# A change to a kernel

A Trainium2 kernel in raw Bass. Each change is traced through the code before it is run; then its result is given, and at the end why.

## The inputs

The reference program's inputs, by name, type and shape:

~~~text
x: float32 [12500, 256]
src: int32 [200000]
dst: int32 [200000]
edge_weight: float32 [200000]
L0_gnn_W: float32 [256, 256]
L0_gnn_b: float32 [256]
L0_gnn_W1: float32 [256, 256]
L0_gnn_b1: float32 [256]
L0_gnn_W2: float32 [256, 256]
L0_gnn_b2: float32 [256]
L0_mix_w_qkv: float32 [256, 768]
L0_mix_b_qkv: float32 [768]
L0_mix_kln_g: float32 [32]
L0_mix_kln_b: float32 [32]
L0_mix_vln_g: float32 [32]
L0_mix_vln_b: float32 [32]
L0_mix_w1: float32 [256, 256]
L0_mix_b1: float32 [256]
L0_mix_w2: float32 [256, 256]
L0_mix_b2: float32 [256]
L0_ffn_gamma: float32 [256]
L0_ffn_beta: float32 [256]
L0_ffn_Wr: float32 [256, 8]
L0_ffn_br: float32 [8]
L0_ffn_W1: float32 [8, 256, 512]
L0_ffn_b1: float32 [8, 512]
L0_ffn_W2: float32 [8, 512, 256]
L0_ffn_b2: float32 [8, 256]
~~~

## The kernel

This version passes the check below. Parts that the changes do not touch are left out, as marked.

~~~python
from contextlib import ExitStack
import concourse.bass as bass
from concourse import mybir
P = 128
N_NODES, D, N_EDGES = 12500, 256, 200000
HEADS, HEADC = 8, 32
N_EXPERTS, HIDDEN = 8, 512
EPS = 1e-5
DC = D // P
HC = HIDDEN // P
BLOCKS = -(-N_NODES // P)
assert BLOCKS % 2 == 0
NODES = BLOCKS * P
PAIRS = BLOCKS // 2
EDGE_COLS = BLOCKS * 16
assert EDGE_COLS * P >= N_EDGES
STEP_TILES = 16
STEPS = 104
TILES = STEPS * STEP_TILES
TILES_USED = N_EDGES // P + BLOCKS
assert TILES >= TILES_USED
FIRST_PAIR = 56
assert all(STEP_TILES * min(FIRST_PAIR + i, STEPS) * BLOCKS >= 2 * (i + 1) * TILES_USED for i in range(PAIRS))
DST_BITS = 14
SPARE = 6
assert ((1 << DST_BITS) - NODES) % (SPARE * P) == 0 and NODES < 1 << DST_BITS and SPARE * D <= TILES
GRANULE_BITS = 3
# ... lines 28 to 34 stand in the diff
PIECES = 6
SAME = 8192.0
GROUP_MASK = 7 << GRANULE_BITS
assert GROUPS_OUT <= 8
NOWHERE = 1 << 17
RANK_COLS = 512 // BLOCKS
RANK_BANKS = -(-LOT // RANK_COLS)
assert LOTS * LOT == EDGE_COLS and LOTS % 4 == 0 and GROUPS_OUT * GRANULE * P < SAME and SLOTS_OUT % 2 == 0
assert PIECES * SLOTS_OUT <= 512 and RANK_BANKS <= 6 and TILES * P < GRANULE * NOWHERE // 2 and LOTS <= P // 2
assert NODES <= 1 << DST_BITS
BANKS_BY_ACT = 3
SIDES = 2
SIDE = LOT // SIDES
assert SIDE * SIDES == LOT
RING = 4
BIAS_PIECES = 3
# ... lines 51 to 55 left out
PARTS = (70, 28)
# ... lines 57 to 60 left out
GROUPS = len(PARTS) * N_EXPERTS
# ... lines 62 to 76 left out
TAIL = 4
BACK_CHUNKS, TAIL_CHUNKS = PARTS[0] // BACK, PARTS[1] // TAIL
assert BACK_CHUNKS * BACK == PARTS[0] and TAIL_CHUNKS * TAIL == PARTS[1] and BACK_CHUNKS % 2 == 0
F32, I32, BF16 = mybir.dt.float32, mybir.dt.int32, mybir.dt.bfloat16
# ... lines 81 to 83 left out
def start_after(eng, sem, count):
    if not isinstance(count, int) or count > 0:
        eng.wait_ge(sem, count)
class Shared:
    pass
def gps_layer(nc, A, out):
    with ExitStack() as whole:
# ... lines 91 to 93 left out
        def sem(name):
            k.sems.append(nc.alloc_semaphore(name=name))
            return k.sems[-1]
# ... lines 97 to 100 left out
        k.sem, k.phase_done = sem, phase_done
        k.sb = lambda name, shape, dt=F32, ctx=whole: ctx.enter_context(nc.sbuf_tensor(name, shape, dt))
        k.ps = lambda name, shape, ctx: ctx.enter_context(nc.psum_tensor(name, shape, F32))
# ... lines 104 to 108 left out
        k.place_dram = nc.dram_tensor("place_dram", [2, LOTS, BLOCKS], BF16).ap()
# ... lines 110 to 175 left out
def sort_phases(k, ctx):
# ... lines 177 to 179 left out
    def lent(columns, dt=F32):
        s.taken += columns
        assert s.taken <= BLOCKS * D
        return room[:, s.taken - columns:s.taken].bitcast(dt)
    s.lent = lent
    s.block2 = lent(EDGE_COLS, BF16).rearrange("p (n two) -> p n two", two=2)
    s.pieces = lent(PIECES * EDGE_COLS // 2, BF16).rearrange("p (v n) -> p v n", v=PIECES)
    s.counts = lent(LOTS * BLOCKS // 2, BF16).rearrange("p (k b) -> p k b", b=BLOCKS)
    s.before = lent(LOT * P // 2, BF16).rearrange("p (c e) -> p c e", e=P)
    s.same = lent(LOT * BLOCKS, BF16).rearrange("p (u c b) -> p u c b", u=2, b=BLOCKS)
    s.step_diff = lent(LOTS * 4 // 2, BF16).rearrange("p (k j) -> p k j", j=4)
    s.not_yet = lent(LOTS)
    s.granule = lent(GROUPS_OUT * P)
# ... lines 193 to 198 stand in the diff
    sort_edges(k, s)
    k.phase_done()
def same_block(dve, s, buf, lot):
    return dve.tensor_tensor(
        s.same[:, buf, :, :].rearrange("p c (b two) -> p c b two", two=2),
        s.iota_b[:, 0:BLOCKS].rearrange("p (b two) -> p b two", two=2).unsqueeze(1).to_broadcast([P, LOT, BLOCKS // 2, 2]),
        s.block2[:, bass.ds(lot * LOT, LOT), :].unsqueeze(2).to_broadcast([P, LOT, BLOCKS // 2, 2]), ALU.is_equal)
def setup(k, s):
    nc, A = k.nc, k.A
    with ExitStack() as ctx:
        sb = lambda name, shape, dt=F32: k.sb(name, shape, dt, ctx)
        lent = s.lent
        s.taken = s.scratch_from
        src, dst, block_i, tmp_i = (lent(EDGE_COLS, I32) for _ in range(4))
        ew = lent(EDGE_COLS)
# ... lines 214 to 228 left out
        granule_i = sb("granule_i", [P, GROUPS_OUT * P], I32)
        granule_col_i = sb("granule_col_i", [P, GROUPS_OUT], I32)
        row_i = sb("row_i", [P, 1], I32)
# ... lines 232 to 239 stand in the diff
        ahead_i = sb("ahead_i", [P, LOTS], I32)
        odd_i = sb("odd_i", [P, LOTS], I32)
        quarter_i = sb("quarter_i", [P, LOTS], I32)
# ... lines 243 to 249 left out
        tiles_v = sb("tiles_v", [P, 2])
# ... lines 251 to 276 left out
        ps_cnt = [k.ps(f"ps_cnt{r}", [P, 512], ctx) for r in range(4)]
        psW = k.ps("psW", [P, 2, 512], ctx)
        psO = k.ps("psO", [P, 512], ctx)
        psC = k.ps("psC", [P, 512], ctx)
# ... lines 281 to 296 stand in the diff
        with nc.Block() as block:
            @block.sync
            def _(sp):
                sp.dma_start(src, A["src"]).then_inc(src_in, 16)
# ... lines 301 to 312 left out
                for at in (*range(0, FIRST_FIELD, SPARE), *range(FIRST_FIELD + BLOCKS, ROW_STEP, SPARE)):
                    sp.dma_start(padded[:, at:at + SPARE, :], spare).then_inc(zeroed, 16)
                for at in range(NODES, 1 << DST_BITS, SPARE * P):
                    sp.dma_start(k.table[at:at + SPARE * P, :].rearrange("(t p) d -> p t d", p=P), spare).then_inc(zeroed, 16)
                sp.wait_ge(rows_cast, 1)
# ... lines 318 to 325 stand in the diff
                sp.dma_start(k.places[:, :], k.places_dram.rearrange("(o b) t -> o (b t)", o=1)).then_inc(places_in, 16)
                sp.wait_ge(places_in, 16)
                sp.wait_ge(place_in, 16)
                sp.wait_ge(zeroed, 144 + 16 * len(range(NODES, 1 << DST_BITS, SPARE * P)))
            @block.scalar
            def _(act):
                with nc.allow_non_contiguous_dma(reason="columns of a few hundred words"):
# ... lines 333 to 342 left out
                                          v.rearrange("(e o) -> e o", o=1)).then_inc(small_in, 16)
                    for c in range(DC):
                        for h in range(HEADS_PER_CHUNK):
# ... lines 346 to 357 stand in the diff
                act.wait_ge(folded, 1)
                act.activation(k.gcn_w[:, :, :], psO[:, :].rearrange("p (c n) -> p c n", c=DC),
                               ACT.Copy).then_inc(fold_copied, 1)
                act.wait_ge(turned_done, 1)
                act.activation(place_rows[:, :, :],
                               ps_cnt[3][0:LOTS, 0:2 * P].rearrange("p (j b) -> p j b", j=2)[:, :, 0:BLOCKS],
                               ACT.Copy).then_inc(rows_cast, 1)
            @block.gpsimd
            def _(pool):
                pool.iota(iota_i[:, :], pattern=[[1, P]], base=0, channel_multiplier=0).then_inc(iota_made, 1)
                pool.iota(step_tile_i[:, :], pattern=[[1, STEP_TILES]], base=0,
                          channel_multiplier=STEP_TILES).then_inc(iota_made, 1)
                pool.iota(row_i[:, :], pattern=[[0, 1]], base=-2, channel_multiplier=1).then_inc(iota_made, 1)
# ... lines 371 to 376 stand in the diff
                pool.memset(tri[:, :], 1.0).then_inc(consts_made, 1)
                pool.memset(differ[:, :], 0.0).then_inc(consts_made, 1)
# ... lines 379 to 381 left out
                pool.affine_select(out=k.ident[:, :], in_=k.ident[:, :], compare_op=ALU.not_equal, fill=1.0,
                                   base=0, pattern=[[-1, P]], channel_multiplier=1).then_inc(diag_made, 1)
                pool.affine_select(out=tri[:, :], in_=tri[:, :], compare_op=ALU.is_gt, fill=0.0,
                                   base=0, pattern=[[1, P]], channel_multiplier=-1).then_inc(diag_made, 1)
                pool.affine_select(out=k.valid[:, :], in_=k.valid[:, :], compare_op=ALU.is_ge, fill=0.0,
                                   base=N_NODES - 1, pattern=[[-P, BLOCKS]],
                                   channel_multiplier=-1).then_inc(diag_made, 1)
                pool.affine_select(out=differ[:, :], in_=differ[:, :], compare_op=ALU.not_equal, fill=1.0,
                                   base=0, pattern=[[-1, P]], channel_multiplier=1).then_inc(diag_made, 1)
# ... lines 391 to 415 stand in the diff
                dve.tensor_copy(s.granule_col, granule_col_i[:, :]).then_inc(const_cast, 1)
                dve.tensor_copy(row[:, :], row_i[:, :]).then_inc(const_cast, 1)
# ... lines 418 to 430 stand in the diff
                dve.tensor_scalar(tmp_i, src, P - 1, 14, ALU.bitwise_and, ALU.logical_shift_left).then_inc(piece_done, 1)
                dve.wait_ge(piece_done, 1)
                dve.tensor_copy(s.pieces[:, 0, :], tmp_i).then_inc(piece_done, 1)
                dve.tensor_scalar(block_i, dst, (P - 1) << 7, None, ALU.bitwise_and).then_inc(piece_done, 1)
                dve.wait_ge(piece_done, 3)
                dve.tensor_copy(s.pieces[:, 1, :], block_i).then_inc(piece_done, 1)
                dve.tensor_scalar(tmp_i, dst, P - 1, None, ALU.bitwise_and).then_inc(piece_done, 1)
                dve.wait_ge(piece_done, 5)
                dve.tensor_copy(s.pieces[:, 2, :], tmp_i).then_inc(piece_done, 1)
# ... lines 440 to 447 stand in the diff
                dve.tensor_tensor(ahead[:, :], upto[:, :], total[:, :], ALU.subtract).then_inc(offs, 1)
                dve.tensor_scalar(edges_i[:, :], upto[:, LOTS - 1:LOTS], float(P - 1), None, ALU.add).then_inc(offs, 1)
                dve.wait_ge(offs, 4)
                dve.tensor_copy(ahead_i[:, :], ahead[:, :]).then_inc(offs, 1)
                dve.tensor_scalar(tiles_i[:, :], edges_i[:, :], 7, None, ALU.arith_shift_right).then_inc(offs, 1)
                dve.wait_ge(offs, 6)
                dve.tensor_scalar(odd_i[:, :], ahead_i[:, :], GRANULE - 1, None, ALU.bitwise_and).then_inc(offs, 1)
                dve.tensor_scalar(quarter_i[:, :], ahead_i[:, :], GRANULE_BITS, None, ALU.arith_shift_right).then_inc(offs, 1)
                dve.tensor_scalar(tiles[:, :], tiles_i[:, :], 1.0, None, ALU.max).then_inc(offs, 1)
                dve.wait_ge(offs, 9)
                dve.tensor_tensor(run_i[:, :], odd_i[:, :], total[:, :], ALU.add).then_inc(offs, 1)
                dve.tensor_scalar(tiles_v[:, 0:1], tiles[:, :], is_block[:, :], None, ALU.mult).then_inc(offs, 1)
                dve.scalar_tensor_tensor(out=key_part[:, :], in0=nowhere[:, :], scalar=2048.0 / NOWHERE, in1=tiles[:, :],
                                         op0=ALU.mult, op1=ALU.add).then_inc(rank_step, 1)
                dve.wait_ge(rank_step, 2)
                dve.scalar_tensor_tensor(out=key[:, :], in0=key_part[:, :], scalar=float(P), in1=row[:, :],
                                         op0=ALU.mult, op1=ALU.add).then_inc(rank_step, 1)
                dve.wait_ge(rank_step, 3)
                dve.tensor_scalar(key_diag[:, :], k.ident[:, :], key[:, :], None, ALU.mult).then_inc(rank_step, 1)
                dve.wait_ge(offs, 11)
                dve.tensor_scalar(run3_i[:, :], run_i[:, :], float(GRANULE - 1), None, ALU.add).then_inc(offs, 1)
                dve.wait_ge(offs, 12)
                dve.tensor_scalar(run4_i[:, :], run3_i[:, :], GRANULE_BITS, None, ALU.arith_shift_right).then_inc(offs, 1)
# ... lines 471 to 473 left out
                dve.tensor_scalar(smaller[:, :], psC[:, 3 * P:4 * P], key[:, :], None, ALU.is_gt).then_inc(rank_step, 1)
                dve.tensor_tensor(rest, ew, s.pieces[:, 3, :], ALU.subtract).then_inc(piece_done, 1)
                dve.wait_ge(piece_done, 8)
                dve.tensor_copy(s.pieces[:, 4, :], rest).then_inc(piece_done, 1)
                dve.wait_ge(piece_done, 9)
                dve.tensor_tensor(rest2, rest, s.pieces[:, 4, :], ALU.subtract).then_inc(piece_done, 1)
                dve.wait_ge(starts_done, 1)
                dve.tensor_copy(start[:, :], ps_cnt[1][:, 64:66]).then_inc(offs, 1)
# ... lines 482 to 524 left out
                dve.tensor_scalar(k.perm[:, :], ps_cnt[0][0:1, 0:BLOCKS + AHEAD], 2.0, None, ALU.add).then_inc(rank_step, 1)
                dve.tensor_scalar(short[:, :], k.valid[:, BLOCKS - 1:BLOCKS], -1.0, 1.0, ALU.mult, ALU.add).then_inc(rank_step, 1)
                dve.wait_ge(rank_step, 8)
                dve.tensor_scalar(cut_off[:, :], ps_cnt[0][:, 0:BLOCKS], float(BLOCKS - 3), short[:, :], ALU.is_equal,
                                  ALU.mult).then_inc(rank_step, 1)
                dve.wait_ge(rank_step, 9)
                dve.tensor_scalar(k.valid[:, :], cut_off[:, :], -1.0, 1.0, ALU.mult, ALU.add).then_inc(rank_step, 1)
# ... lines 532 to 544 left out
                for c in range(DC):
                    for t in range(2):
                        dve.scalar_tensor_tensor(
                            out=k.wkv[:, c, t * D:(t + 1) * D].rearrange("p (h e) -> p h e", e=HEADC),
                            in0=kv_mean[:, c, t, :].unsqueeze(2).to_broadcast([P, HEADS, HEADC]), scalar=-1.0 / HEADC,
                            in1=view[:, c, 1 + t, :, :], op0=ALU.mult, op1=ALU.add).then_inc(centred, 1)
                for t in range(2):
                    dve.scalar_tensor_tensor(
                        out=k.bkv[:, t * D:(t + 1) * D].rearrange("p (h e) -> p h e", e=HEADC),
                        in0=b_mean[:, t, :].unsqueeze(2).to_broadcast([1, HEADS, HEADC]), scalar=-1.0 / HEADC,
                        in1=bview[:, 1 + t, :, :], op0=ALU.mult, op1=ALU.add).then_inc(centred, 1)
                dve.tensor_tensor(k.bias_sum, k.bias_sum, k.bias_tmp, ALU.add).then_inc(centred, 1)
                dve.wait_ge(folded, 2)
# ... lines 558 to 576 stand in the diff
                pe.matmul(psC[:, 3 * P:4 * P], k.ones[:, :], key_diag[:, :], start=True, stop=True).then_inc(keys_spread, 1)
                pe.wait_ge(big_in, 6 * 16)
                pe.wait_ge(small_in, 16 * N_SMALL_DMAS)
# ... lines 580 to 584 left out
                pe.matmul(ps_cnt[1][:, 0:LOTS], tri[:, :], run4[:, :], start=True, stop=True)
                pe.wait_ge(rank_step, 5)
                pe.matmul(ps_cnt[1][:, 64:66], smaller[:, :], tiles_v[:, :], start=True, stop=True).then_inc(starts_done, 1)
# ... lines 588 to 594 left out
                pe.matmul(ps_cnt[2][:, 0:LOTS], differ[:, :], shift[:, :], start=True, stop=True).then_inc(diff_done, 1)
                for j in range(2):
                    last = pe.transpose(ps_cnt[3][0:LOTS, j * P:(j + 1) * P], place_part[:, j, :], k.ident[:, :])
                last.then_inc(turned_done, 1)
                pe.matmul(psC[:, 0:P], k.ones[:, :], diag[:, :], start=True, stop=True).then_inc(start_row, 1)
                pe.wait_ge(rank_step, 6)
                pe.matmul(ps_cnt[0][:, 0:P], k.ones[:, :], perm_diag[:, :], start=True, stop=True).then_inc(perm_spread, 1)
# ... lines 602 to 613 left out
def sort_edges(k, s):
# ... lines 615 to 617 left out
    with ctx:
        sb = lambda name, shape, dt=F32: k.sb(name, shape, dt, ctx)
# ... lines 620 to 625 left out
        q = sb("sort_q", [P, LOT])
        others = sb("sort_others", [P, 2, BLOCKS])
        own = sb("sort_own", [P, 1])
        q_i = sb("sort_q_i", [P, LOT], I32)
        lane_i = sb("sort_lane_i", [P, LOT], I32)
        high_i = sb("sort_high_i", [P, LOT], I32)
        low_i = sb("sort_low_i", [P, LOT], I32)
        slot_i = sb("sort_slot_i", [P, LOT], I32)
        lane2 = sb("sort_lane2", [P, LOT, 2], BF16)
        slot2 = sb("sort_slot2", [P, LOT, 2], BF16)
        rec = sb("sort_rec", [P, 2, SLOTS_OUT, 2])
        moved = sb("sort_moved", [P, GROUPS_OUT])
        addr = sb("sort_addr", [P, 2, GROUPS_OUT], I32)
        ps_rank = [k.ps(f"ps_rank{g}", [P, 512], ctx) for g in range(RANK_BANKS)]
        ps_out = k.ps("ps_out", [P, 512], ctx)
# ... lines 641 to 647 stand in the diff
            k.sem("sort_" + name) for name in ("same_done ranked reduced q_done split_done slot_done lane2_done slot2_done lane_done "
            "eq_done valued_done piece2_done passed_done moved_done shifted addr_done out_done rec_done held own_made picked "
            "act_ranked").split())
        BY_DVE = RANK_BANKS - BANKS_BY_ACT
        COLS_BY_ACT = RANK_COLS * BANKS_BY_ACT
        REDUCED_CREDIT, PICK_CREDIT, ONE, TWO, VALUED_CREDIT = BY_DVE, COLS_BY_ACT, 1, 2, 2 * SIDES
        SCATTERS = 16 * GROUPS_OUT
        cols = lambda g: range(g * RANK_COLS, min((g + 1) * RANK_COLS, LOT))
        pairs = lambda a: a.rearrange("p (n two) -> p n two", two=2)
        def lots(eng, body):
            for h in range(2):
                body(h, h, 0, 2)
            with eng.Fori(1, LOTS // 2 - 1) as i:
# ... lines 661 to 666 left out
        with nc.Block() as block:
            @block.sync
            def _(sp):
                for c in range(EARLY_CHUNKS):
                    for u, at in enumerate(k.naturals(sp, EARLY_CHUNK * c, EARLY_CHUNK)):
                        n = EARLY_CHUNK * c + u
                        sp.dma_start(k.x_early[:, n:n + 1, :], x_blocks[:, bass.ds(at, 1), :]).then_inc(early_in, 16)
                sp.wait_ge(early_in, 16 * EARLY_CHUNK * EARLY_CHUNKS)
            @block.gpsimd
            def _(pool):
                def body(n, h, i, left):
                    pool.wait_ge(rec_done, n + 1 + ONE)
                    pool.wait_ge(addr_done, n + 1)
                    pool.sem_inc(held, 1)
# ... lines 681 to 690 left out
            def _(act):
                act.wait_ge(own_made, 1)
                def picks(n, h):
                    act.wait_ge(q_done, n + ONE)
                    for g in range(BANKS_BY_ACT):
                        act.wait_ge(act_ranked, BANKS_BY_ACT * n + g + 1)
                        for m in cols(g):
                            at = (m - cols(g).start) * BLOCKS
                            act.wait_ge(picked, COLS_BY_ACT * n + m - 1 + PICK_CREDIT)
# ... lines 700 to 705 stand in the diff
                    for side in range(SIDES):
                        act.activation(piece2[:, h, side, :, :, :],
                                       s.pieces[:, :, bass.ds(n * LOT + side * SIDE, SIDE)].unsqueeze(3).to_broadcast(
                                           [P, PIECES, SIDE, 2]), ACT.Copy).then_inc(piece2_done, 1)
# ... lines 710 to 715 stand in the diff
            def _(dve):
                dve.memset(own[:, :], -SAME).then_inc(own_made, 1)
                dve.sem_inc(reduced, REDUCED_CREDIT)
                dve.sem_inc(picked, PICK_CREDIT)
                dve.sem_inc(q_done, ONE)
                dve.sem_inc(valued_done, VALUED_CREDIT)
                dve.sem_inc(rec_done, ONE)
                dve.sem_inc(shifted, ONE)
                def positions(n):
                    for g in range(BANKS_BY_ACT, RANK_BANKS):
                        c = cols(g)
# ... lines 727 to 733 left out
                    dve.wait_ge(q_done, n + 1 + ONE)
                    dve.tensor_scalar(lane_i[:, :], q_i[:, :], GRANULE_BITS, P - 1, ALU.arith_shift_right,
                                      ALU.bitwise_and).then_inc(split_done, 1)
                    dve.tensor_scalar(high_i[:, :], q_i[:, :], 7, GROUP_MASK, ALU.arith_shift_right,
                                      ALU.bitwise_and).then_inc(split_done, 1)
                    dve.tensor_scalar(low_i[:, :], q_i[:, :], GRANULE - 1, None, ALU.bitwise_and).then_inc(split_done, 1)
                    dve.wait_ge(split_done, 3 * n + 3)
                    dve.tensor_tensor(slot_i[:, :], high_i[:, :], low_i[:, :], ALU.bitwise_or).then_inc(slot_done, 1)
                    dve.tensor_copy(lane2[:, :, :], lane_i[:, :].unsqueeze(2).to_broadcast([P, LOT, 2])).then_inc(lane2_done, 1)
                    dve.wait_ge(slot_done, n + 1)
                    dve.tensor_copy(slot2[:, :, :], slot_i[:, :].unsqueeze(2).to_broadcast([P, LOT, 2])).then_inc(slot2_done, 1)
                def routes(n, h):
                    dve.wait_ge(lane2_done, n + 1)
                    dve.tensor_tensor(in_lane[:, h, :, :].rearrange("p c (l two) -> p c l two", two=2),
                                      pairs(s.iota_b).unsqueeze(1).to_broadcast([P, LOT, P // 2, 2]),
                                      lane2[:, :, :].unsqueeze(2).to_broadcast([P, LOT, P // 2, 2]),
                                      ALU.is_equal).then_inc(lane_done, 1)
                    dve.wait_ge(slot2_done, n + 1)
                    dve.tensor_tensor(in_slot[:, :, :].rearrange("p c (s two) -> p c s two", two=2),
                                      pairs(s.iota_b[:, 0:SLOTS_OUT]).unsqueeze(1).to_broadcast([P, LOT, SLOTS_OUT // 2, 2]),
                                      slot2[:, :, :].unsqueeze(2).to_broadcast([P, LOT, SLOTS_OUT // 2, 2]),
                                      ALU.is_equal).then_inc(eq_done, 1)
                    dve.wait_ge(eq_done, n + 1)
                    for side in range(SIDES):
                        dve.wait_ge(piece2_done, SIDES * n + side + 1)
                        dve.tensor_tensor(
                            valued[:, h, side, :, :, :].rearrange("p v c (s two) -> p v c s two", two=2),
                            in_slot[:, side * SIDE:(side + 1) * SIDE, :].rearrange("p c (s two) -> p c s two", two=2).unsqueeze(
                                1).to_broadcast([P, PIECES, SIDE, SLOTS_OUT // 2, 2]),
                            piece2[:, h, side, :, :, :].unsqueeze(3).to_broadcast([P, PIECES, SIDE, SLOTS_OUT // 2, 2]),
                            ALU.mult).then_inc(valued_done, 1)
                def leave(n, h, i):
                    dve.wait_ge(moved_done, n + 1 + TWO)
                    dve.tensor_reduce(moved[:, :], MOVED, AX.X, ALU.add).then_inc(shifted, 1)
                    start_after(dve, scattered[h], SCATTERS * i)
                    dve.wait_ge(shifted, n + 1 + ONE)
                    dve.tensor_tensor(addr[:, h, :], moved[:, :], s.granule_col, ALU.add).then_inc(addr_done, 1)
                    dve.wait_ge(out_done, n + 1)
                    dve.tensor_reduce(rec[:, h, :, :], OUT.rearrange("p (w j) s -> p s w j", w=2), AX.X,
                                      ALU.add).then_inc(rec_done, 1)
                for h in range(2):
                    same_block(dve, s, h, h).then_inc(same_done, 1)
                positions(0)
                def body(n, h, i, left):
                    routes(n, h)
                    if left > 1:
                        same_block(dve, s, h, n + 2).then_inc(same_done, 1)
                    if left > 0:
                        positions(n + 1)
                    leave(n, h, i)
                lots(dve, body)
# ... lines 785 to 792 stand in the diff
                            pe.wait_ge(picked, COLS_BY_ACT * (n - 1) + RANK_COLS * (g + 1) + PICK_CREDIT)
                        else:
# ... lines 795 to 800 stand in the diff
                                             start=False, stop=(m == c[-1]), skip_group_check=True)
                        last.then_inc(act_ranked if g < BANKS_BY_ACT else ranked, 1)
                def moves(n, h):
                    pe.wait_ge(passed_done, n + 1)
                    pe.wait_ge(shifted, n + ONE)
                    for g in range(GROUPS_OUT):
                        last = pe.matmul(MOVED[:, g, :], passed[:, h, g * P:(g + 1) * P],
                                         s.step_diff[:, bass.ds(n, 1), 0:3][:, 0, :], start=True, stop=True)
                    last.then_inc(moved_done, 1)
                def compact(n, h):
                    pe.wait_ge(lane_done, n + 1)
                    pe.wait_ge(rec_done, n + ONE)
                    for c in range(LOT):
                        side, at = c // SIDE, c % SIDE
                        if at == 0:
                            pe.wait_ge(valued_done, SIDES * n + side + 1 + VALUED_CREDIT)
                        last = pe.matmul(OUT, in_lane[:, h, c, :], valued[:, h, side, :, at, :], start=(c == 0),
# ... lines 818 to 828 stand in the diff
    nc, A = k.nc, k.A
    TRIPS = TILES // P
    GROUP = P // 2
# ... lines 832 to 839 left out
    HIGH, LOW = P // 32, 32
    EW_PIECES = 3
    WIDE = EW_PIECES * HIGH
    HALF_BANK = GROUP // 2
    READY = [BLOCKS * P * j // TILES_USED for j in range(TRIPS)] + [BLOCKS]
# ... lines 845 to 848 left out
    with ExitStack() as ctx:
        sb = lambda name, shape, dt=F32: k.sb(name, shape, dt, ctx)
        lent = k.acc[:, BLOCKS - 2 * TRIPS:, :].rearrange("p (r g) w -> p r g w", r=2)
# ... lines 852 to 858 left out
        pieces = bias_room[:, 0:2 * D].bitcast(BF16)[:, 0:BIAS_PIECES * D].rearrange("p (v d) -> p v d", d=D)
# ... lines 860 to 865 left out
        high2 = sb("rows_high2", [P, TILES, 2], BF16)
        low2 = sb("rows_low2", [P, TILES, 2], BF16)
        last_ew3 = sb("rows_ew3", [P, TILES - FIRST, EW_PIECES, 2], BF16)
        iota_b = sb("rows_iota_b16", [P, LOW], BF16)
# ... lines 870 to 873 left out
        at_high = sb("rows_at_high", [P, GROUP, HIGH], BF16)
        at_low = sb("rows_at_low", [P, 2, GROUP, LOW], BF16)
# ... lines 876 to 908 left out
        pairs = lambda a: a.rearrange("p (n two) -> p n two", two=2)
# ... lines 910 to 914 left out
        with nc.Block() as block:
            @block.sync
            def _(sp):
                for n, g in enumerate(range(0, TRIPS, 4)):
                    part = slice(g, span(g).stop)
# ... lines 920 to 934 left out
                def put_table(j):
                    at = k.naturals(sp, READY[j], len(ready(j)))
# ... lines 937 to 1018 left out
            def _(dve):
# ... lines 1020 to 1027 left out
                def inverses(c):
                    at = slice(blocks_of(c).start, blocks_of(c).stop)
# ... lines 1030 to 1056 left out
                for n, g in enumerate(range(0, TRIPS, 4)):
                    part = slice(g, span(g).stop)
# ... lines 1059 to 1061 left out
                for n, (w, g) in enumerate(turns):
                    part = slice(g * P, span(g).stop * P)
# ... lines 1064 to 1084 left out
                def one_hots(g):
                    r = g % 2
                    part = slice(g * GROUP, (g + 1) * GROUP)
# ... lines 1088 to 1105 left out
                def keep(g):
# ... lines 1107 to 1109 left out
                    for q in range(2):
                        at = g % 2 * GROUP + q * HALF_BANK
# ... lines 1112 to 1162 left out
            def _(pe):
# ... lines 1164 to 1183 left out
                for g in range(GROUPS_T + 2):
                    r = g % 2
                    if g < GROUPS_T:
# ... lines 1187 to 1189 left out
                        for t in range(GROUP):
                            at = t % HALF_BANK * WIDE
# ... lines 1192 to 1214 left out
def gather_and_mix(k):
# ... lines 1216 to 1224 left out
    SLOT = STEP_TILES // 2
    WIDE = P + 1
    with ExitStack() as ctx:
        sb = lambda name, shape, dt=F32: k.sb(name, shape, dt, ctx)
# ... lines 1229 to 1273 left out
        two = lambda bank: bank.rearrange("p (c n) -> p c n", c=2)
# ... lines 1275 to 1279 left out
        both = range(2)
# ... lines 1281 to 1334 left out
        with nc.Block() as block:
# ... lines 1336 to 1502 left out
            def _(dve):
# ... lines 1504 to 1515 left out
                def make_pick(h, t):
                    made = dve.tensor_scalar(pick[:, h, t, :], k.iota_row[:, :], loc[:, h, t:t + 1], ewt[:, h, t:t + 1],
# ... lines 1518 to 1561 left out
                def shifted():
# ... lines 1563 to 1627 left out
                def step(n, h, mode, base, q, turn):
# ... lines 1629 to 1636 left out
                    for t in range(STEP_TILES):
                        make_pick(1 - h, t)
                        half, at = t // SLOT, t % SLOT
# ... lines 1640 to 1665 left out
            def _(pe):
# ... lines 1667 to 1778 left out
                def step(n, h, mode, base, q, turns):
# ... lines 1780 to 1783 left out
                    for t in range(STEP_TILES):
# ... lines 1785 to 1794 left out
                        half, at = t // SLOT, t % SLOT
# ... lines 1796 to 1812 left out
def route(k):
    nc = k.nc
    with ExitStack() as ctx:
        sb = lambda name, shape, dt=F32: k.sb(name, shape, dt, ctx)
# ... lines 1817 to 1821 left out
        gap = sb("gap", [P, BLOCKS])
# ... lines 1823 to 1825 left out
        SLOT = 2 * TOP
        halves = range(len(PARTS))
        size = N_EXPERTS * TOP * BLOCKS
        keep, count = (k.arena[:, n * size:(n + 1) * size] for n in range(2))
# ... lines 1830 to 1838 left out
        base = sb("base4", [P, GROUPS])
# ... lines 1840 to 1865 left out
        def lent(n):
            begin = taken[0]
            taken[0] += n // 2
            return free[:, begin:begin + n // 2].bitcast(BF16)
# ... lines 1870 to 1885 left out
        shape = [P, BLOCKS, N_EXPERTS]
# ... lines 1887 to 1896 left out
        with nc.Block() as block:
# ... lines 1898 to 1917 left out
            def _(pool):
# ... lines 1919 to 1924 left out
                pool.iota(code_i[:, :], pattern=[[FEW * ROW_STEP, BLOCKS // FEW]], base=FIRST_FIELD * ROW_STEP,
                          channel_multiplier=1).then_inc(made, 1)
                pool.wait_ge(tri_made, 1)
                pool.affine_select(out=tri[:, :], in_=tri[:, :], compare_op=ALU.is_gt, fill=0.0,
                                   base=0, pattern=[[1, P]], channel_multiplier=-1).then_inc(made, 1)
                pool.memset(powers[:, :, :], 0.0).then_inc(powers_made, 1)
                for u in range(X_UNROLL + 1):
                    pool.wait_ge(powers_made, 1 + 2 * u)
                    for h in range(2):
                        pool.affine_select(out=powers[:, h, :], in_=powers[:, h, :], compare_op=ALU.not_equal,
                                           fill=float(GROUPS ** u), base=P * h - u, pattern=[[-X_UNROLL, X_TRIPS]],
                                           channel_multiplier=1).then_inc(powers_made, 1)
# ... lines 1937 to 2044 left out
            def _(pe):
                pe.wait_ge(counted, 1)
                pe.wait_ge(made, ALL_MADE)
                for f in halves:
                    last = of_part(count, f)[:, :, TOP * PARTS[f] - 1]
                    pe.matmul(ps_n[:, f * N_EXPERTS:(f + 1) * N_EXPERTS], tri[:, :], last, start=True, stop=True)
                    total = pe.matmul(ps_n[:, GROUPS + f * N_EXPERTS:GROUPS + (f + 1) * N_EXPERTS], k.ones[:, :], last,
# ... lines 2052 to 2069 left out
def experts(k):
    nc, A = k.nc, k.A
    with ExitStack() as ctx:
        sb = lambda name, shape, dt=F32: k.sb(name, shape, dt, ctx)
# ... lines 2074 to 2140 left out
        with nc.Block() as block:
            @block.sync
            def _(sp):
# ... lines 2144 to 2168 left out
                for c in range(TAIL_CHUNKS):
                    if c >= TAILS:
                        sp.wait_ge(tail_added, TOP * TAIL * (c - TAILS + 1))
                    at = PARTS[0] + c * TAIL
# ... lines 2173 to 2343 left out
~~~

## The check

Each version is built for the chip and then run in the instruction-level simulator with its race detector on. The run must end, and the outputs must be finite and agree with the reference within bounds. A version can fail by a data race, a semaphore race, a deadlock, NaN or inf, wrong values, a read of memory that it has not written, or a refusal by the build. The simulator fills memory that was never written with NaN and refuses most reads of bytes that still belong to an earlier tile.

## Change 1, to the kernel above

~~~diff
--- before.py
+++ after.py
@@ -28,7 +28,14 @@
 GRANULE = 1 << GRANULE_BITS
 LOT = 28
 LOTS = EDGE_COLS // LOT
-CNT_ROWS = LOT + 2
+PLACE_ROW = 32
+CNT_ROWS = PLACE_ROW + 2
+assert LOT <= PLACE_ROW
+LOW_BLOCKS, HIGH_BLOCKS, SIDE_BY_SIDE = 8, 16, 2
+HIST_ROWS, HIST_COLS = SIDE_BY_SIDE * HIGH_BLOCKS, SIDE_BY_SIDE * LOW_BLOCKS
+HIST_LOTS = 512 // HIST_COLS
+HIST_BANKS = -(-(EDGE_COLS // LOT) // HIST_LOTS)
+assert LOW_BLOCKS * HIGH_BLOCKS >= BLOCKS and LOT % SIDE_BY_SIDE == 0 and HIST_BANKS == 2
 EARLY_CHUNK, EARLY_CHUNKS = 4, 3
 GROUPS_OUT = -(-(LOT * P + BLOCKS * 2 * (GRANULE - 1)) // (GRANULE * P))
 SLOTS_OUT = GROUPS_OUT * GRANULE
@@ -193,6 +200,7 @@
     s.granule_col = lent(GROUPS_OUT)
     s.earlier = lent(P // 2, BF16)
     s.iota_b = lent(P // 2, BF16)
+    s.choose = lent(LOT, BF16)
     s.scratch_from = s.taken
     setup(k, s)
     k.phase_done()
@@ -232,8 +240,20 @@
         row = sb("row", [P, 1])
         is_block = sb("is_block", [P, 1])
         nowhere = sb("nowhere", [P, 1])
-        choose = sb("choose", [P, 2 * CNT_ROWS], BF16)
-        ones_b = sb("ones_b", [P, 1], BF16)
+        row_before = sb("row_before", [P, 1])
+        far = sb("far", [P, 1])
+        gap_i = sb("gap_i", [HIST_ROWS, LOW_BLOCKS, BLOCKS], I32)
+        gap = sb("gap_of_blocks", [HIST_ROWS, LOW_BLOCKS, BLOCKS])
+        high_of_row_i = sb("high_of_row_i", [P, SIDE_BY_SIDE], I32)
+        high_of_row = sb("high_of_row", [P, SIDE_BY_SIDE])
+        to_block = sb("to_block", [HIST_ROWS, SIDE_BY_SIDE, LOW_BLOCKS, BLOCKS])
+        hist = sb("hist", [HIST_ROWS, LOTS, HIST_COLS])
+        two_lots = s.same.rearrange("p u c b -> p (u c b)")
+        n_high, n_low = 2 * LOT * HIGH_BLOCKS, 2 * LOT * LOW_BLOCKS
+        at_high = two_lots[:, 0:2 * n_high].rearrange("p (u c b) -> p u c b", u=2, b=HIGH_BLOCKS)
+        at_low = two_lots[:, 2 * n_high:2 * (n_high + n_low)].rearrange("p (u c b) -> p u c b", u=2, b=LOW_BLOCKS)
+        high2, low2 = (s.pieces[:, 2 * j:2 * j + 2, :].rearrange("p v n -> p (v n)").rearrange("p (n two) -> p n two", two=2)
+                       for j in range(2))
         total = sb("total", [P, LOTS])
         upto = sb("upto", [P, LOTS])
         ahead = sb("ahead", [P, LOTS])
@@ -281,16 +301,16 @@
         src_in, dst_in, ew_in, small_in, big_in = (k.sem(n) for n in ("src_in", "dst_in", "ew_in", "small_in", "big_in"))
         iota_made, consts_made, diag_made = k.sem("iota_made"), k.sem("consts_made"), k.sem("diag_made")
         zero_made, zeroed = k.sem("zero_made"), k.sem("zeroed")
-        (const_cast, split_done, same_done, hist_done, cnt_copied, total_done, offs, starts_done, diff_done, turned_done,
+        (const_cast, split_done, pair_high, pair_low, hist_done, cnt_copied, total_done, offs, starts_done, diff_done, turned_done,
          rows_cast, place_out, place_in, start_row, piece_done) = (
-            k.sem(n) for n in ("const_cast split_done same_done hist_done cnt_copied total_done offs starts_done diff_done "
+            k.sem(n) for n in ("const_cast split_done pair_high pair_low hist_done cnt_copied total_done offs starts_done diff_done "
                                "turned_done rows_cast place_out place_in start_row piece_done").split())
         wT_ready, wT_copied = k.sem("wT_ready"), k.sem("wT_copied")
         folded, fold_copied, wq_ready = k.sem("folded"), k.sem("fold_copied"), k.sem("wq_ready")
         centred, places_ready, tiles_begun = k.sem("centred"), k.sem("places_ready"), k.sem("tiles_begun")
         places_out, places_in = k.sem("places_out"), k.sem("places_in")
         rank_step, keys_spread, perm_spread = k.sem("rank_step"), k.sem("keys_spread"), k.sem("perm_spread")
-        HIST_CREDIT, CNT_CREDIT = 2, 4
+        counts_cleared, before_step, select_step = k.sem("counts_cleared"), k.sem("before_step"), k.sem("select_step")
         rows = lambda w: w.rearrange("(c p) n -> p c n", p=P)
         col = lambda b: b.rearrange("(c p) -> p c", p=P)
         heads_q = A["b_qkv"].rearrange("(h t e) -> h t e", t=3, e=HEADC)
@@ -318,8 +338,8 @@
                 with nc.allow_non_contiguous_dma(reason="rows of 98 words, two for each lot"):
                     sp.dma_start(k.place_dram.rearrange("j k b -> k j b"), place_rows[:, :, :]).then_inc(place_out, 16)
                 sp.wait_ge(place_out, 16)
-                sp.wait_ge(total_done, 1)
-                sp.dma_start(s.counts[0:2, :, :], k.place_dram).then_inc(place_in, 16)
+                sp.wait_ge(counts_cleared, 1)
+                sp.dma_start(s.counts[PLACE_ROW:PLACE_ROW + 2, :, :], k.place_dram).then_inc(place_in, 16)
                 sp.wait_ge(places_ready, 1)
                 sp.dma_start(k.places_dram, places_i[0:STEPS, :]).then_inc(places_out, 16)
                 sp.wait_ge(places_out, 16)
@@ -346,12 +366,11 @@
                             act.dma_start(k.bq[h * HEADC:(h + 1) * HEADC, c:c + 1],
                                           heads_q[c * HEADS_PER_CHUNK + h, 0:1, :].rearrange("o e -> e o")
                                           ).then_inc(small_in, 16)
-                act.sem_inc(cnt_copied, CNT_CREDIT)
-                with act.Fori(0, LOTS // 4) as i:
-                    for r in range(4):
-                        act.wait_ge(hist_done, 4 * i + r + 1 + HIST_CREDIT)
-                        act.activation(s.counts[0:CNT_ROWS, bass.ds(4 * i + r, 1), :],
-                                       ps_cnt[r][0:CNT_ROWS, 0:BLOCKS].unsqueeze(1), ACT.Copy).then_inc(cnt_copied, 1)
+                act.wait_ge(hist_done, LOTS // 2)
+                for g in range(HIST_BANKS):
+                    n = min(HIST_LOTS, LOTS - g * HIST_LOTS)
+                    act.activation(hist[:, g * HIST_LOTS:g * HIST_LOTS + n, :].rearrange("p k b -> p (k b)"),
+                                   ps_cnt[g][0:HIST_ROWS, 0:n * HIST_COLS], ACT.Copy).then_inc(cnt_copied, 1)
                 for w, to in enumerate((gcn_WT, k.wqT)):
                     act.wait_ge(wT_ready, w + 1)
                     act.activation(to[:, :, :], psW[:, :, 0:D], ACT.Copy).then_inc(wT_copied, 1)
@@ -371,6 +390,9 @@
                 pool.iota(granule_i[:, :], pattern=[[1, GROUPS_OUT * P]], base=0, channel_multiplier=0).then_inc(iota_made, 1)
                 pool.iota(granule_col_i[:, :], pattern=[[P, GROUPS_OUT]], base=NOWHERE // 2,
                           channel_multiplier=1).then_inc(iota_made, 1)
+                pool.iota(gap_i[:, :, :], pattern=[[-1, LOW_BLOCKS], [1, BLOCKS]], base=0, channel_multiplier=0).then_inc(iota_made, 1)
+                pool.iota(high_of_row_i[:, :], pattern=[[-LOW_BLOCKS * HIGH_BLOCKS, SIDE_BY_SIDE]], base=0,
+                          channel_multiplier=LOW_BLOCKS).then_inc(iota_made, 1)
                 pool.memset(zero, 0.0).then_inc(zero_made, 1)
                 pool.memset(k.ones[:, :], 1.0).then_inc(consts_made, 1)
                 pool.memset(k.ident[:, :], 0.0).then_inc(consts_made, 1)
@@ -391,25 +413,41 @@
                 pool.wait_ge(diag_made, 4)
                 pool.affine_select(out=differ[:, :], in_=differ[:, :], compare_op=ALU.not_equal, fill=-1.0,
                                    base=1, pattern=[[-1, P]], channel_multiplier=1).then_inc(diag_made, 1)
+                pool.memset(s.counts[0:CNT_ROWS, :, :], 0.0).then_inc(counts_cleared, 1)
             @block.vector
             def _(dve):
-                dve.wait_ge(iota_made, 5)
+                dve.wait_ge(iota_made, 7)
                 dve.tensor_copy(s.iota_b, iota_i[:, :]).then_inc(const_cast, 1)
                 dve.wait_ge(src_in, 16)
+                dve.tensor_scalar(block_i, src, 10, None, ALU.arith_shift_right).then_inc(split_done, 1)
+                dve.tensor_scalar(tmp_i, src, 7, LOW_BLOCKS - 1, ALU.arith_shift_right, ALU.bitwise_and).then_inc(split_done, 1)
+                dve.wait_ge(split_done, 2)
+                dve.tensor_copy(high2, block_i.unsqueeze(2).to_broadcast([P, EDGE_COLS, 2])).then_inc(split_done, 1)
+                dve.tensor_copy(low2, tmp_i.unsqueeze(2).to_broadcast([P, EDGE_COLS, 2])).then_inc(split_done, 1)
+                dve.memset(s.choose, 0.0).then_inc(const_cast, 1)
+                dve.wait_ge(const_cast, 2)
+                dve.memset(s.choose[:, LOT:LOT + 1], 1.0).then_inc(const_cast, 1)
+                dve.memset(tiles_v[:, 1:2], 1.0).then_inc(rank_step, 1)
+                dve.wait_ge(split_done, 4)
+                pairs = lambda a: a.rearrange("p (n two) -> p n two", two=2)
+                for i in range(LOTS // 2):
+                    h = i % 2
+                    part = slice(2 * LOT * i, 2 * LOT * (i + 1))
+                    start_after(dve, hist_done, i - 1)
+                    for at, of, count, made in ((at_high, high2, HIGH_BLOCKS, pair_high), (at_low, low2, LOW_BLOCKS, pair_low)):
+                        shape = [P, 2 * LOT, count // 2, 2]
+                        dve.tensor_tensor(at[:, h, :, :].rearrange("p c (b two) -> p c b two", two=2),
+                                          pairs(s.iota_b[:, 0:count]).unsqueeze(1).to_broadcast(shape),
+                                          of[:, part, :].unsqueeze(2).to_broadcast(shape), ALU.is_equal).then_inc(made, 1)
                 dve.tensor_scalar(block_i, src, 7, None, ALU.arith_shift_right).then_inc(split_done, 1)
-                dve.wait_ge(split_done, 1)
+                dve.tensor_copy(high_of_row[:, :], high_of_row_i[:, :]).then_inc(select_step, 1)
+                dve.tensor_copy(gap[:, :, :], gap_i[:, :, :]).then_inc(select_step, 1)
+                dve.wait_ge(split_done, 5)
                 dve.tensor_copy(s.block2, block_i.unsqueeze(2).to_broadcast([P, EDGE_COLS, 2])).then_inc(split_done, 1)
-                dve.memset(choose[:, :], 0.0).then_inc(const_cast, 1)
-                dve.wait_ge(const_cast, 2)
-                dve.memset(choose[:, CNT_ROWS + 1:CNT_ROWS + 2], 1.0).then_inc(const_cast, 1)
-                dve.memset(ones_b[:, :], 1.0).then_inc(const_cast, 1)
-                dve.memset(tiles_v[:, 1:2], 1.0).then_inc(rank_step, 1)
-                dve.wait_ge(split_done, 2)
-                dve.sem_inc(hist_done, HIST_CREDIT)
-                with dve.Fori(0, LOTS // 2) as i:
-                    for h in range(2):
-                        dve.wait_ge(hist_done, 2 * i + h - 1 + HIST_CREDIT)
-                        same_block(dve, s, h, 2 * i + h).then_inc(same_done, 1)
+                dve.wait_ge(select_step, 2)
+                for d in range(SIDE_BY_SIDE):
+                    dve.tensor_scalar(to_block[:, d, :, :], gap[:, :, :], high_of_row[0:HIST_ROWS, d:d + 1], None,
+                                      ALU.is_equal).then_inc(select_step, 1)
                 dve.tensor_copy(k.iota_row[:, :], iota_i[:, :]).then_inc(const_cast, 1)
                 dve.tensor_copy(step_tile[:, :], step_tile_i[:, :]).then_inc(const_cast, 1)
                 dve.tensor_copy(s.granule, granule_i[:, :]).then_inc(const_cast, 1)
@@ -418,13 +456,18 @@
                 dve.wait_ge(diag_made, 5)
                 dve.scalar_tensor_tensor(out=s.earlier, in0=k.ident[:, :], scalar=SAME, in1=tri[:, :], op0=ALU.mult,
                                          op1=ALU.add).then_inc(const_cast, 1)
-                dve.wait_ge(const_cast, 9)
+                dve.wait_ge(const_cast, 8)
                 dve.tensor_scalar(is_block[:, :], row[:, :], float(BLOCKS - 2), None, ALU.is_lt).then_inc(const_cast, 1)
+                dve.tensor_scalar(far[:, :], row[:, :], float(PLACE_ROW) - 2.5, -float(P), ALU.is_gt, ALU.mult).then_inc(before_step, 1)
+                dve.wait_ge(before_step, 1)
+                dve.scalar_tensor_tensor(out=row_before[:, :], in0=row[:, :], scalar=2.0, in1=far[:, :], op0=ALU.add,
+                                         op1=ALU.add).then_inc(before_step, 1)
+                dve.wait_ge(before_step, 2)
                 dve.tensor_scalar(s.before[0:CNT_ROWS, :, :],
                                   k.iota_row[0:CNT_ROWS, 0:LOT].unsqueeze(2).to_broadcast([CNT_ROWS, LOT, P]),
-                                  row[0:CNT_ROWS, :], None, ALU.is_gt).then_inc(const_cast, 1)
+                                  row_before[0:CNT_ROWS, :], None, ALU.is_gt).then_inc(const_cast, 1)
                 dve.memset(total[:, :], 0.0).then_inc(const_cast, 1)
-                dve.wait_ge(const_cast, 11)
+                dve.wait_ge(const_cast, 10)
                 dve.tensor_scalar(nowhere[:, :], is_block[:, :], -float(NOWHERE), float(NOWHERE), ALU.mult,
                                   ALU.add).then_inc(const_cast, 1)
                 dve.wait_ge(dst_in, 16)
@@ -440,8 +483,8 @@
                 dve.wait_ge(ew_in, 16)
                 dve.tensor_copy(s.pieces[:, 3, :], ew).then_inc(piece_done, 1)
                 dve.wait_ge(total_done, 1)
-                dve.wait_ge(const_cast, 13)
-                dve.tensor_copy(total[0:BLOCKS, :], ps_cnt[0][0:BLOCKS, 0:LOTS]).then_inc(offs, 1)
+                dve.wait_ge(const_cast, 12)
+                dve.tensor_copy(total[0:BLOCKS, :], ps_cnt[2][0:BLOCKS, 0:LOTS]).then_inc(offs, 1)
                 dve.wait_ge(offs, 1)
                 dve.tensor_tensor_scan(upto[:, :], k.ones[:, 0:LOTS], total[:, :], 0.0, ALU.mult, ALU.add).then_inc(offs, 1)
                 dve.wait_ge(offs, 2)
@@ -558,19 +601,23 @@
                 dve.tensor_tensor(k.gcn_c[:, :], psC[:, 256:256 + DC], gcn_b1[:, :], ALU.add).then_inc(fold_copied, 1)
             @block.tensor
             def _(pe):
-                pe.wait_ge(const_cast, 4)
-                with pe.Fori(0, LOTS // 4) as i:
-                    for r in range(4):
-                        pe.wait_ge(same_done, 4 * i + r + 1)
-                        pe.wait_ge(cnt_copied, 4 * i + r - 3 + CNT_CREDIT)
-                        for c in range(LOT):
-                            last = pe.matmul(ps_cnt[r][0:CNT_ROWS, 0:BLOCKS], choose[:, CNT_ROWS - 1 - c:2 * CNT_ROWS - 1 - c],
-                                             s.same[:, r % 2, c, :], start=(c == 0), stop=(c == LOT - 1))
-                        last.then_inc(hist_done, 1)
-                pe.wait_ge(cnt_copied, LOTS + CNT_CREDIT)
-                for n in range(LOTS):
-                    last = pe.matmul(ps_cnt[0][0:BLOCKS, n:n + 1], s.counts[0:CNT_ROWS, n, :], ones_b[0:CNT_ROWS, :],
-                                     start=True, stop=True)
+                for i in range(LOTS // 2):
+                    h = i % 2
+                    pe.wait_ge(pair_high, i + 1)
+                    pe.wait_ge(pair_low, i + 1)
+                    for c in range(0, 2 * LOT, SIDE_BY_SIDE):
+                        lot, at = 2 * i + c // LOT, c % LOT
+                        bank = ps_cnt[lot // HIST_LOTS][0:HIST_ROWS, lot % HIST_LOTS * HIST_COLS:][:, 0:HIST_COLS]
+                        last = pe.matmul(bank, at_high[:, h, c:c + SIDE_BY_SIDE, :].rearrange("p c b -> p (c b)"),
+                                         at_low[:, h, c:c + SIDE_BY_SIDE, :].rearrange("p c b -> p (c b)"), start=(at == 0),
+                                         stop=(at + SIDE_BY_SIDE == LOT))
+                    last.then_inc(hist_done, 1)
+                pe.wait_ge(cnt_copied, HIST_BANKS)
+                pe.wait_ge(select_step, 2 + SIDE_BY_SIDE)
+                for d in range(SIDE_BY_SIDE):
+                    for b in range(LOW_BLOCKS):
+                        last = pe.matmul(ps_cnt[2][0:BLOCKS, 0:LOTS], to_block[:, d, b, :], hist[:, :, d * LOW_BLOCKS + b],
+                                         start=(d == 0 and b == 0), stop=(d + 1 == SIDE_BY_SIDE and b + 1 == LOW_BLOCKS))
                 last.then_inc(total_done, 1)
                 pe.wait_ge(diag_made, 5)
                 pe.wait_ge(rank_step, 4)
@@ -641,7 +688,9 @@
         ps_addr = k.ps("ps_addr", [P, 512], ctx)
         OUT = ps_out[:, 0:PIECES * SLOTS_OUT].rearrange("p (v s) -> p v s", v=PIECES)
         MOVED = ps_addr[:, 0:3 * GROUPS_OUT].rearrange("p (g j) -> p g j", j=3)
+        COUNTED = [ps_addr[0:LOT, (1 + h) * P:(1 + h) * P + BLOCKS] for h in range(2)]
         scattered = [k.sem(f"scattered{h}") for h in range(2)]
+        counted, cnt_kept = k.sem("sort_counted"), k.sem("sort_cnt_kept")
         (same_done, ranked, reduced, q_done, split_done, slot_done, lane2_done, slot2_done, lane_done, eq_done,
          valued_done, piece2_done, passed_done, moved_done, shifted, addr_done, out_done, rec_done, held, own_made, picked,
          act_ranked) = (
@@ -700,6 +749,10 @@
                             last = act.activation(others[:, (m + h) % 2, :], ps_rank[g][:, at:at + BLOCKS], ACT.Relu, bias=own[:, :],
                                                   accum_out=q[:, m:m + 1])
                             last.then_inc(picked, 1)
+                def keep_counts(n, h):
+                    act.wait_ge(counted, n + 1)
+                    act.activation(s.counts[0:LOT, bass.ds(n, 1), :], COUNTED[h].unsqueeze(1), ACT.Copy).then_inc(cnt_kept, 1)
+                keep_counts(0, 0)
                 picks(0, 0)
                 def body(n, h, i, left):
                     act.wait_ge(valued_done, SIDES * (n - 1) + VALUED_CREDIT)
@@ -710,6 +763,7 @@
                     act.wait_ge(moved_done, n - 1 + TWO)
                     act.activation(passed[:, h, :], s.granule, ACT.Sign, bias=s.not_yet[:, bass.ds(n, 1)]).then_inc(passed_done, 1)
                     if left > 0:
+                        keep_counts(n + 1, 1 - h)
                         picks(n + 1, 1 - h)
                 lots(act, body)
             @block.vector
@@ -785,8 +839,13 @@
             @block.tensor
             def _(pe):
                 pe.sem_inc(moved_done, TWO)
+                def count(n, h):
+                    pe.wait_ge(same_done, n + 1)
+                    for c in range(LOT):
+                        last = pe.matmul(COUNTED[h], s.choose[:, LOT - c:2 * LOT - c], s.same[:, h, c, :], start=(c == 0),
+                                         stop=(c == LOT - 1))
+                    last.then_inc(counted, 1)
                 def ranks(n, h):
-                    pe.wait_ge(same_done, n + 1)
                     for g in range(RANK_BANKS):
                         c = cols(g)
                         if g < BANKS_BY_ACT:
@@ -795,6 +854,9 @@
                             pe.wait_ge(reduced, BY_DVE * (n - 1) + g - BANKS_BY_ACT + 1 + REDUCED_CREDIT)
                         pe.matmul(ps_rank[g][:, 0:BLOCKS * len(c)], s.earlier, s.same[:, h, c.start:c.stop, :],
                                   start=True, stop=False, skip_group_check=True)
+                    pe.wait_ge(cnt_kept, n + 1)
+                    for g in range(RANK_BANKS):
+                        c = cols(g)
                         for m in c:
                             last = pe.matmul(ps_rank[g][:, (m - c.start) * BLOCKS:(m - c.start + 1) * BLOCKS],
                                              s.before[0:CNT_ROWS, m, :], s.counts[0:CNT_ROWS, bass.ds(n, 1), :][:, 0, :],
@@ -818,11 +880,13 @@
                                          stop=(c == LOT - 1))
                     last.then_inc(out_done, 1)
                 for h in range(2):
+                    count(h, h)
                     ranks(h, h)
                 def body(n, h, i, left):
                     moves(n, h)
                     compact(n, h)
                     if left > 1:
+                        count(n + 2, h)
                         ranks(n + 2, h)
                 lots(pe, body)
 def degrees_rows_table(k):
~~~

### Trace

1. Hunks in order.
- a. Constants: `PLACE_ROW` 32, `CNT_ROWS` 34, `HIST_ROWS` 32, `HIST_COLS` 16, `HIST_LOTS` 32, `HIST_BANKS` 2. BLOCKS is 98, EDGE_COLS 1568, LOTS 56.
- b. `s.choose`, lent, 56 bf16 columns.
- c. New tiles `row_before`, `far`, `gap_i`, `gap`, `high_of_row(_i)`, `to_block`, `hist`. `at_high` and `at_low` alias `s.same`. `high2` and `low2` alias pieces 0-1 and 2-3.
- d. New semaphores; the credits go.
- e. The place DMA goes to `s.counts[32:34]` and waits on `counts_cleared`.
- f. ACT copies `ps_cnt[0..1]` to `hist`.
- g. Two iotas and a memset of `s.counts[0:34]` on Pool.
- h. DVE builds the split one-hots, `to_block` and `row_before`; `const_cast` counts drop by 1.
- i. `total` is read from `ps_cnt[2]`.
- j. PE histogram matmuls and the fold into `ps_cnt[2]`.
- k. Sort phase: `COUNTED` in `ps_addr`, `counted`, `cnt_kept`, `keep_counts` on ACT, `count` on PE.

2. Shapes. `two_lots` has 5488 bf16 columns. n_high is 896 and n_low 448, so 2688 are used. `high2` is 3136 = 1568·2. Lot 55 lands in bank 1, columns 368:384. The ACT copies cover 512 and 384 columns, exactly those written. The new SBUF is about 16 KB per partition; the total cannot be formed from the printed lines.

3. `const_cast`. The increments are iota_b 1, the choose memsets 2 and 3, five copies 4 to 8, earlier 9, is_block 10, before 11, total 12, nowhere 13. Each sits one below the old value, as the old waits 9, 11 and 13 became 8, 10 and 12. Further waits on it may lie in left-out lines. `iota_made` now reaches 7, matching the wait.

4. Histogram handshake. DVE trip i waits for `hist_done` ≥ i−1. Trip 2 waits for 1, which means PE trip 0 has read buffer 0. Trip 27 waits for 26, which covers trip 25, the last reader of buffer 1. PE trip i waits for `pair_high` and `pair_low` at i+1. `hist_done` ends at 28 = `LOTS // 2`, ACT's wait.

5. Several groups share one bank, with `start=(at == 0)` per lot. A start clears bits and leaves data. Each lot's 14 matmuls finish before the next lot's start, so no open group loses its bits.

6. Values of `total`. Row p = d·16+hi and column d'·8+lo count src block hi·8+lo on the diagonal d = d'. `high_of_row[p,d]` = 8p − 128d and `gap[lo,b]` = b − lo. They are equal when b = 8·hi+lo for p in half d. In the other half the value is negative or ≥128. For d=1 and p=15 it is −8, while gap is at least −7, so nothing matches. The fold is right.

7. Aliases on DVE. Does `block_i = src>>7` overwrite before the `high2` copy reads? `wait_ge(split_done, 4)` precedes it. `s.block2` waits for 5. Pieces 0 to 3 are later overwritten on DVE, after the loop read `high2` and `low2`. The wait `select_step` ≥ 2 is met by DVE instructions issued after the loop. The Trainium skill, "DVE: scalar operands, raw-bit mode, write accounting and state across instructions", calls the DVE queue one in-order queue, so the loop's reads are behind that wait. The write of `tmp_i` for piece 0 falls behind `split_done` 4 as well.

8. `row_before`. row = p−2, and `far` is −128 for row > 29.5, that is p ≥ 32. So `row_before` is p below 32 and p−128 above. `before[p,m]` = (m > row_before) selects earlier columns, and always rows 32 and 33. Rows 28 to 31 give 0 against counts cleared to 0, which are finite. `s.choose[:, 28−c:56−c]` has its one at position c, so column c counts into row c.

9. `ps_cnt` reuse. `ps_cnt[1]` and `ps_cnt[0]` are rewritten by PE after its `cnt_copied` ≥ 2 wait. `ps_cnt[2]` is rewritten by the `differ` matmul, whose `shift` operand comes from DVE after `total` was copied; the wait sits in left-out lines 588 to 594. The place DMA waits for `counts_cleared`. The removed `total_done` wait guarded reads of counts rows that setup no longer makes.

10. Sort handshake. PE runs count(0), ranks(0), count(1), ranks(1). ranks(0) waits for `cnt_kept` 1, and ACT's first `keep_counts(0,0)` needs only `counted` 1. ranks(1), g<3, waits for `picked` 15+5(g+1)−15 shifted by n−1=0, at most 30, which picks(0) supplies. `cnt_kept` 2 comes in ACT body 0 after the piece2 copies and `passed`. Their waits are `valued_done` 0, `moved_done` 1 and credits. In a middle trip, ranks(n+2) needs keep_counts(n+2) from ACT body n+1, whose waits are valued(n) and moved(n); PE issued moves(n) earlier. The last keep is n=55, in body 54 (left 1). No cycle shows in the printed waits.

11. Bank `ps_addr` now holds MOVED (columns 0:15, all partitions) and both COUNTED (128:226 and 256:354, partitions 0 to 27). The Trainium skill, "PSUM — Partial Sum Buffer", states that two engines on one bank × quadrant collide even on disjoint columns. Each pair of engines follows.
- ACT keep(0) against PE count(1): count(1) follows ranks(0)'s `cnt_kept` ≥ 1 wait. Ordered.
- ACT keep(1) against moves(0): moves(0) follows ranks(1)'s `cnt_kept` ≥ 2. Ordered; likewise keep(n+2) precedes moves(n+1).
- DVE `tensor_reduce(moved, MOVED)` in leave(n) against PE count(n+2). The reduce waits only on `moved_done`. In DVE body n the order is routes(n), same_block(n+2), positions(n+1), leave(n). count(n+2) waits on `same_done` ≥ n+3, raised by same_block(n+2), before leave(n). compact(n) waits on `lane_done` n+1 and `valued_done` from routes(n), and on `rec_done` n+ONE, from leave(n−1). PE's wait on `shifted` for reduce(n) comes only in moves(n+1). For n=0, count(2) writes columns 128:226 of quadrant 0 while nothing orders it against DVE's read of MOVED in that quadrant.
- The same reduce against ACT keep(n+2): ACT waits on `counted` n+3, valued(n) and moved(n), and none of these follows the reduce. Two readers on one bank × quadrant are also unordered.

12. Correction check on timing. compact(0) is 28 matmuls and DVE first runs positions(1), so the reduce and count(2) fall close together. No wait closes the gap either way. The bytes differ, so values suffer only through a collision.

13. Weighing. The setup arithmetic, semaphore counts and the sort handshake close, and no deadlock shows. The remaining fault is the unordered pair in bank `ps_addr`: DVE's read of MOVED against PE's `count(n + 2, h)` and ACT's `keep_counts`, first at n=0. The forecast is a PSUM bank conflict reported as a data race; a pass would need that overlap to go unflagged.

Verdict before the run: it fails with a data race (chance of passing: 25 in 100).

### Result

The version failed with a data race.

~~~text
PsumBankConflict: PSUM bank conflict (core 0): DVE READ(ps_addr) and the earlier PE WRITE(ps_addr) both use PSUM bank 7, partitions 0-31, and nothing orders them: the earlier instruction is PE instruction #999 and engine DVE is only synchronized with PE instructions through #953.
Prior Instruction I-2462 :  PE Matmult out=[dt.float32@ps_addr_set+128:[[512, 28], [1, 98]]] in=[dt.bfloat16@acc_set+23282:[[50176, 128], [1, 98]], dt.bfloat16@acc_set+28997:[[50176, 128], [1, 28]]] start_tensor_calc=False stop_tensor_calc=False tile_size=(128, 32) tile_position=(0, 0) 
Current Instruction I-2028 : DVE TensorReduce wait:S[sort_moved_done]>=3 out=[dt.float32@sort_moved_set:[[5, 128], [1, 5]]] in=[dt.float32@ps_addr_set:[[512, 128], [3, 5], [1, 3]]] op=AluOpType.add axis=AxisListType.X  update:S[sort_shifted]++1
~~~

## Trying a fix

Step 11 found this. PE #999, at offset 128, is column c = 17 of `count(2, 0)`: 21616 + 17·98 = 23282, 28986 + 28 − 17 = 28997. DVE I-2028 is `leave(0)`'s reduce of MOVED. A wait on `shifted` before `count(n + 2, h)` orders both `count` and `keep_counts`.

~~~diff
--- before.py
+++ after.py
@@ -887,4 +887,5 @@
                     compact(n, h)
                     if left > 1:
+                        pe.wait_ge(shifted, n + 1 + ONE)
                         count(n + 2, h)
                         ranks(n + 2, h)
~~~

With its credit, `shifted` reaches n + 2 once reduce(n) is done, so count(n + 2) and ACT's later keep follow that read. The reduce needs moves(n) and, through positions(n + 1), ranks(n + 1), all issued earlier on PE, so no cycle shows. Reduce(n + 1) follows moves(n + 1), which is behind the new wait. Left-out lines of `positions` and faults in later phases remain the risk; the chance is good. Chance of passing: 86 in 100.

The patched version passed the check.

The run confirms that the wait on `shifted` orders both sides of `ps_addr` in the simulator; the patched version was not run on a chip. It cures the fault. Given up: in the steady body, `count(n + 2, h)` and `ranks(n + 2, h)` can no longer start while DVE is still in `positions(n + 1)`. The base 28986 assumes that `s.taken` starts at 0, in left-out lines. No bank is free for `COUNTED`: 6 + 2 are taken.

## Why change 1 failed

Before the change the printed code wrote `ps_addr` only in `moves`, and `moved_done` and `shifted` ordered those writes against the reduce. `COUNTED` brought a second writer and a second reader into the bank, which those waits do not fully cover.

The rule stands in the message and in the Trainium skill, "PSUM — Partial Sum Buffer": two engines on one bank × quadrant collide even at disjoint columns. A chip would be harmed when the accesses overlap, with status 1004 and wrong values read (not run).

The trace in hindsight. Step 11 decided it, by the right cause. The message confirms that an overlap on disjoint columns is flagged.

False numbers, none decisive:
- Step 3, "Each sits one below the old value": counts 1 to 3 are unchanged; only those after the removed `ones_b` memset drop by 1.
- Step 10, "15+5(g+1)−15": for n = 1 the wait is 15+5(g+1), so 20, 25, 30.
- Step 10, "`valued_done` 0": it is 2·(−1)+4 = 2.
- Steps 10 and 11, "valued(n) and moved(n)": ACT body n+1 waits for 2n+4 and n+2, which less the credits is valued(n−1) and moved(n−1).

Step 9 (`ps_cnt[2]` reuse) and step 10's "body 54 (left 1)" rested on left-out lines. Step 12's timing was a guess. The patched version leaves those lines unchanged, so they raise nothing in the simulator. The message does not name the DVE and ACT pair.

To carry over. When a change puts a new region into a PSUM bank already in use, list every engine that touches that bank × quadrant and find waits that order each pair of accesses by two different engines, whatever the columns. The old readers' waits do not cover a write issued after the one that they wait for.
